# A change to a kernel

A Trainium2 kernel in raw Bass. Each change is traced through the code before it is run; then its result is given, and at the end why.

## The inputs

From the reference program:

~~~python
kernel_name = 'mk_gnn_preln_d1_gnn_r8_f48694'
_drawn_inputs = setup_inputs
def setup_inputs(seed: int=0):
    np.random.seed(seed)
    _w = jnp.asarray
    def _rec_inputs():
        import jax
        import jax.numpy as jnp
        _gk = jax.random.key(seed)
        x = -0.0003713 + 1 * jax.random.normal(jax.random.fold_in(_gk, 1), (12500, 128), jnp.float32)
        src = jax.random.randint(jax.random.fold_in(_gk, 2), (200000,), 0, 12500, jnp.int32)
        dst = jax.random.randint(jax.random.fold_in(_gk, 3), (200000,), 0, 12500, jnp.int32)
        _o = jnp.argsort(dst, stable=True)
        src = src[_o]
        dst = dst[_o]
        edge_attr_48 = -4.21973e-05 + 0.999841 * jax.random.normal(jax.random.fold_in(_gk, 11), (200000, 48), jnp.float32)
        return (x, src, dst, edge_attr_48)
    x, src, dst, edge_attr_48 = _rec_inputs()
    def _L0_gnn_setup():
        import jax, jax.numpy as jnp
        import numpy as np
        N_NODES = 12500
        N_EDGES = 200000
        NODE_DIM = 128
        EDGE_DIM = 48
        HID = 256
        OUT_DIM = 128
        IN_DIM = NODE_DIM + EDGE_DIM
        key = jax.random.key(seed)
        ks = jax.random.split(key, 10)
        def glorot(k, fan_in, fan_out):
            s = (6.0 / (fan_in + fan_out)) ** 0.5
            return jax.random.uniform(k, (fan_in, fan_out), jnp.float32, -s, s)
        return {'x': jax.random.normal(ks[0], (N_NODES, NODE_DIM), jnp.float32), 'edge_attr': jax.random.normal(ks[1], (N_EDGES, EDGE_DIM), jnp.float32), 'edge_index': jax.random.randint(ks[2], (2, N_EDGES), 0, N_NODES, jnp.int64), 'W1': glorot(ks[3], IN_DIM, HID), 'b1': jnp.zeros((HID,), jnp.float32), 'W2': glorot(ks[4], HID, HID), 'b2': jnp.zeros((HID,), jnp.float32), 'W3': glorot(ks[5], HID, OUT_DIM), 'b3': jnp.zeros((OUT_DIM,), jnp.float32)}
    _L0_gnn_all = _L0_gnn_setup()
    _L0_gnn_in = {k: v for k, v in _L0_gnn_all.items() if k in ('W1', 'b1', 'W2', 'b2', 'W3', 'b3')}
    del _L0_gnn_all
    return {'x': x, 'src': src, 'dst': dst, 'edge_attr_48': edge_attr_48, 'L0_gnn_W1': _L0_gnn_in['W1'], 'L0_gnn_b1': _L0_gnn_in['b1'], 'L0_gnn_W2': _L0_gnn_in['W2'], 'L0_gnn_b2': _L0_gnn_in['b2'], 'L0_gnn_W3': _L0_gnn_in['W3'], 'L0_gnn_b3': _L0_gnn_in['b3']}
def setup_inputs(seed=0):
    import zlib
    import numpy as np
    out = dict(_drawn_inputs(seed))
    spreads = {'L0_gnn_b1': (0.0, 0.273), 'L0_gnn_b2': (0.0, 0.1), 'L0_gnn_b3': (0.0, 0.1)}
    factors = {}
    for name, (base, spread) in spreads.items():
        noise = np.random.default_rng([zlib.crc32(name.encode()), seed]).standard_normal(out[name].shape)
        drawn = base * np.exp(spread * noise) if base else spread * noise
        out[name] = jnp.asarray(drawn.astype(out[name].dtype))
    for name, factor in factors.items():
        out[name] = (out[name] * factor).astype(out[name].dtype)
    return out
~~~

## The kernel

This version passes the check below. Parts that the changes do not touch are left out, as marked.

~~~python
from contextlib import ExitStack
import concourse.bass as bass
from concourse import mybir
ALU = mybir.AluOpType
ACT = mybir.ActivationFunctionType
AX = mybir.AxisListType
F32 = mybir.dt.float32
F32R = mybir.dt.float32r
I32 = mybir.dt.int32
def gnn_kernel(nc, x, dst, edge_attr, W1, b1, W2, b2, W3, b3, out):
    N, D = x.shape
    E, ED = edge_attr.shape
    HID = W1.shape[1]
    P = 128
    M = HID // P
    EPS = 1e-5
    PER = 4
    GROUP = P * PER
    NG = -(-E // GROUP)
    TAIL_P = (E - (NG - 1) * GROUP) // PER
    NPG = GROUP * N // E
    GPT = 14
    HALF = GPT // 2
    TILE = NPG * GPT
    TP = TILE // PER
    NT = -(-N // TILE)
    LAST_P = (N - (NT - 1) * TILE) // PER
    BANK = 512
    OVER = BANK - TILE
    WINDOW = 42
    REACH = (WINDOW - 1) / 2
    EARLY = 3
    SLACK = EARLY * NPG
    ROWS = 4
    FULL_ROWS = NG // P
    LAST_G = NG - FULL_ROWS * P
    FAR = float(1 << 20)
    ROW2 = 64
    MAGIC = 1.5 * 2.0 ** 23
    assert N * GROUP == NPG * E and E % PER == 0 and N % PER == 0
    SLOT = 16
    PAIRS = GPT // 2
    STAGED = PAIRS * WINDOW
    SHIFT = EARLY + 1
    NB = NT + 1
    assert SHIFT % 2 == 0 and NG + SHIFT > NT * GPT and NG + SHIFT <= NT * GPT + HALF
    assert WINDOW <= OVER and FULL_ROWS == ROWS - 1
    LOOP_FIRST, LOOP_END = 4, 22
    WARM0, WARM1 = 10, 6
    STEPS = NT + 2
    def groups_of(b, half):
        g0 = b * GPT - SHIFT + half * HALF
        if not isinstance(b, int):
            return g0, 0, HALF, HALF
        at = max(0, -g0)
        n = max(0, min(HALF, NG - g0))
        return g0 + at, at, n, min(n, max(at, NG - 1 - g0))
    def nodes_p(t):
        return LAST_P if isinstance(t, int) and t == NT - 1 else TP
    with ExitStack() as ctx:
        def sb(name, shape, dt=F32):
            return ctx.enter_context(nc.sbuf_tensor(name, shape, dt))
        def ps(name, shape, dt=F32):
            return ctx.enter_context(nc.psum_tensor(name, shape, dt))
        def sem(name):
            return ctx.enter_context(nc.semaphore(name))
# ... lines 67 to 72 left out
        w3 = sb("w3", [P, M, D])
        b1c = sb("b1c", [P, M])
        b2c = sb("b2c", [P, M])
        b3r = sb("b3r", [P, D])
        zeros = sb("zeros", [P, 1])
        silu_try = sb("silu_try", [P, 1])
        ident = sb("ident", [P, P])
# ... lines 80 to 97 left out
        onehot = sb("onehot", [P, 4, HALF * PER, WINDOW])
        staged = sb("staged", [ROW2 + ED, 2, PAIRS, WINDOW])
        agg_carry = sb("agg_carry", [ED, NT * TILE + OVER])
        POOL_ZEROS = 2 * TILE
        ACT_ZEROS = (POOL_ZEROS, 14 * TILE, 25 * TILE, NT * TILE + OVER)
# ... lines 103 to 111 left out
        resid = sb("resid", [P, 2, PER, D])
# ... lines 113 to 119 left out
        h1_lo = sb("h1_lo", [P, M, TILE], F32R)
        ones = resid[:, 1, 0, :]
        out_t = sb("out_t", [P, 2, PER, D])
        load_w = out_t[:, :, :, :].rearrange("p k q d -> p (k q d)")
# ... lines 124 to 128 left out
        tile_cols = xn[:, 1].rearrange("p q d -> p (q d)")[:, 0:TILE]
        tile_i = resid[:, 1].rearrange("p q d -> p (q d)")[:, 0:TILE].bitcast(I32)
        gen_raw = resid[:, 0].rearrange("p q d -> p (q d)")[:, 0:PER * ED].rearrange("p (j d) -> p j d", j=PER)
        gen_cols = sb("gen_cols", [P, PER])
        agg_ps = ps("agg_ps", [P, 2, BANK])
        tp = ps("tp", [P, BANK])
        stage = ps("stage", [P, BANK])
        z = ps("z", [P, M, BANK])
        z3 = ps("z3", [P, PER, D])
        row_banks = (z[:, 0, :], z[:, 1, :], z3[:, :, :].rearrange("p q d -> p (q d)"), tp)
        gen_row_banks = row_banks[0:FULL_ROWS] + (stage,)
        invalid_sum = z[0:1, 1, 500:502]
        def rows_turned(c, banks=row_banks):
            return banks[c][:, 0:PER * (P if c < FULL_ROWS else LAST_G)].rearrange("p (j r) -> p j r", j=PER)
        s_weights = sem("weights_loaded")
        s_const = sem("const_loaded")
        s_first = sem("first_dst_loaded")
        s_dst0 = sem("first_dst_rows_loaded")
# ... lines 147 to 156 left out
        s_relrow = sem("rel_rows_ready")
        s_relT = sem("rel_transposed")
        s_rel = sem("rel_ready")
        s_gen_rows = sem("general_rows")
        s_gen_relT = sem("general_transposed")
        s_gen_raw = sem("general_edges_loaded")
        s_gen_onehot = sem("general_onehot")
        s_gen_sum = sem("general_summed")
        s_gen_chain = sem("general_chain")
        s_carry0 = sem("carry_zeroed")
        s_carry0_act = sem("carry_zeroed_by_act")
        s_edges = [sem(f"edges_loaded{k}") for k in range(4)]
        s_onehot = sem("onehot_ready")
        s_summed = sem("half_summed")
        s_stage_clear = sem("stage_clear")
        s_staged = sem("sums_staged")
        s_placed = sem("batch_placed")
        s_closed = sem("bank_closed")
        s_clear = sem("bank_clear")
        s_agg = sem("agg_ready")
        s_agg_hi = sem("agg_hi_ready")
        s_agg_lo = sem("agg_lo_ready")
        s_w_hi = sem("weights_hi_ready")
        s_w_lo = sem("weights_lo_ready")
        s_carried = sem("overhang_carried")
        s_x = [sem(f"x_loaded{k}") for k in range(2)]
        s_stats = sem("stats_ready")
        s_mv = sem("meanvar_ready")
        s_eps = sem("vareps_ready")
        s_rstd = sem("rstd_ready")
        s_nmr = sem("minus_mean_rstd_ready")
        s_plain = sem("resid_without_b3")
        s_xn = sem("xn_ready")
        s_resid = sem("resid_ready")
        s_tp = sem("transposed")
        s_hT = sem("hT_hi_ready")
        s_hT_lo = sem("hT_lo_ready")
        s_z1 = sem("z1_ready")
        s_h1 = sem("h1_ready")
        s_h1_hi = sem("h1_hi_ready")
        s_h1_lo = sem("h1_lo_ready")
        s_z2 = sem("z2_ready")
        s_h2 = sem("h2_ready")
        s_z3 = sem("z3_ready")
        s_out = sem("out_ready")
        s_stored = [sem(f"out_stored{k}") for k in range(2)]
        block = ctx.enter_context(nc.Block())
        def wait(eng, s, count):
            if isinstance(count, int) and count <= 0:
                return
            eng.wait_ge(s, count)
        def pipeline(eng, step):
            for i in range(1, LOOP_FIRST):
                step(i, i % 2)
            with eng.Fori(LOOP_FIRST, LOOP_END, 2) as i:
                for u in range(2):
                    step(i + u, u)
            for i in range(LOOP_END, STEPS):
                step(i, i % 2)
        def where_invalid(eng, engine_type, body):
            eng.wait_ge(s_off, 1)
            _, (flag,) = nc.values_load_multi_w_load_instructions(
                any_invalid[0:1, 0:1], engines=[engine_type], min_val=0, max_val=NG,
                skip_runtime_bounds_check_because="it counts groups")
            with eng.If(flag):
                body()
        def has(i, lag, count):
            return not isinstance(i, int) or 0 <= i - lag < count
        def slot_turn(i, parity):
            return (i - parity) // 2 + 1
        @block.sync
        def _(sp):
# ... lines 229 to 232 left out
            def load_edges(i, parity, half):
                g0, at, n, full = groups_of(i, half)
                slot = 2 * parity + half
                wait(sp, s_summed, 2 * (i - 2) + half + 1)
                sp.dma_start(raw[:, slot, at:full].rearrange("p g j d -> p g (j d)"),
                             edge_attr[bass.ds(g0 * GROUP, (full - at) * GROUP), :].rearrange(
                                 "(g p j) d -> p g (j d)", p=P, j=PER)).then_inc(s_edges[slot], 16)
                if full < n:
                    sp.dma_start(raw[0:TAIL_P, slot, full].rearrange("p j d -> p (j d)"),
                                 edge_attr[E - TAIL_P * PER:E, :].rearrange(
                                     "(p j) d -> p (j d)", j=PER)).then_inc(s_edges[slot], 16)
            def load_x(t, parity):
                wait(sp, s_plain, t - 1)
                np_ = nodes_p(t)
                of = x[bass.ds(t * TILE, np_ * PER), :].rearrange("(q p) d -> p q d", q=PER)
                for a, b in ([(0, TP)] if np_ == TP else [(0, 96), (96, np_)]):
                    sp.dma_start(x_t[a:b, parity], of[a:b]).then_inc(s_x[parity], 16)
            def store(t, parity):
                sp.wait_ge(s_out, t + 1)
                np_ = nodes_p(t)
                to = out[bass.ds(t * TILE, np_ * PER), :].rearrange("(q p) d -> p q d", q=PER)
                for a, b in ([(0, TP)] if np_ == TP else [(0, 96), (96, np_)]):
                    sp.dma_start(to[a:b], out_t[a:b, parity]).then_inc(s_stored[parity], 16)
            sp.dma_start(first_i[:, 0:FULL_ROWS], rows[:, :, 0], allow_slow_non_contiguous=True).then_inc(s_first, 16)
            sp.dma_start(dst_rows[:, 0, :], rows[:, 0, :]).then_inc(s_dst0, 16)
            sp.dma_start(first_i[0:LAST_G - 1, FULL_ROWS:ROWS], last_rows[:, 0:1],
                         allow_slow_non_contiguous=True).then_inc(s_first, 16)
            sp.dma_start(first_i[LAST_G - 1:LAST_G, FULL_ROWS:ROWS],
                         dst[E - n:E - n + 1].rearrange("(r e) -> r e", r=1)).then_inc(s_first, 16)
# ... lines 262 to 275 left out
            load_edges(1, 1, 1)
            sp.dma_start(b1c[:, :], b1.rearrange("(m p) -> p m", p=P), allow_slow_non_contiguous=True).then_inc(s_const, 16)
            sp.dma_start(b2c[:, :], b2.rearrange("(m p) -> p m", p=P), allow_slow_non_contiguous=True).then_inc(s_const, 16)
            sp.dma_start(b3r[:, :], b3.rearrange("(r n) -> r n", r=1).broadcast_to([P, D])).then_inc(s_const, 16)
            sp.dma_start(w3[:, :, :], W3.rearrange("(m p) n -> p m n", p=P)).then_inc(s_const, 16)
            load_x(1, 1)
            for t in (2, 3):
                for half in range(2):
                    load_edges(t, t % 2, half)
            def general_loads():
                def load(gr, rows):
                    sp.dma_start(gen_raw[0:rows].rearrange("p j d -> p (j d)"),
                                 edge_attr[bass.ds(gr * GROUP, rows * PER), :].rearrange(
                                     "(p j) d -> p (j d)", j=PER)).then_inc(s_gen_raw, 16)
                load(0, P)
                with sp.Fori(1, NG - 1) as gr:
                    sp.wait_ge(s_gen_sum, gr * NT)
                    load(gr, P)
                sp.wait_ge(s_gen_sum, (NG - 1) * NT)
                load(NG - 1, TAIL_P)
            where_invalid(sp, mybir.EngineType.SP, general_loads)
            def step(i, parity):
                if has(i, -1, NT):
                    load_x(i + 1, 1 - parity)
                for half in range(2):
                    if has(i, -3, NT) or has(i, -3, NB) and half == 0:
                        load_edges(i + 3, 1 - parity, half)
                if has(i, 2, NT):
                    store(i - 2, parity)
# ... lines 305 to 307 left out
        WEIGHTS, CONSTS = 16 * 4, 16 * 4
        @block.gpsimd
        def _(pool):
# ... lines 311 to 325 left out
            def rstd_of(i, parity):
                np_ = nodes_p(i)
                pool.wait_ge(s_eps, i + 1)
                wait(pool, s_xn, i - 1)
                wait(pool, s_nmr, i - 1)
                pool.tensor_tensor(rstd[0:np_, parity], vareps[0:np_, :], minus_half[0:np_, :],
                                   ALU.pow).then_inc(s_rstd, 1)
            def step(i, parity):
                if has(i, -1, NT):
                    rstd_of(i + 1, 1 - parity)
# ... lines 336 to 341 left out
        def _(act):
            def clear_bank(k):
                act.activation(agg_ps[0:ED, k, :], zeros[0:ED, :].broadcast_to([ED, BANK]),
                               ACT.Copy).then_inc(s_clear, 1)
            act.wait_ge(s_pool_const, 3)
            act.activation(silu_try[:, :], zeros[:, :], ACT.Silu)
            def clear_carry(k):
                a, b = ACT_ZEROS[k:k + 2]
                act.activation(agg_carry[:, a:b], zeros[0:ED, :].broadcast_to([ED, b - a]),
                               ACT.Copy).then_inc(s_carry0_act, 1)
            def rel_of(c):
                n = P if c < FULL_ROWS else LAST_G
                act.wait_ge(s_relT, c + 1)
                act.activation(rel[:, c * P:c * P + n, :], rows_turned(c).rearrange("p j r -> p r j"),
                               ACT.Copy).then_inc(s_rel, 1)
            def stage_sums(t, parity):
                act.wait_ge(s_summed, 2 * t + 2)
                wait(act, s_placed, t - 1)
                act.activation(staged[ROW2:ROW2 + ED, parity].rearrange("d k w -> d (k w)"),
                               stage[ROW2:ROW2 + ED, 0:STAGED],
                               ACT.Copy).then_inc(s_staged, 1)
            act.activation(stage[:, :], zeros[:, :].broadcast_to([P, BANK]), ACT.Copy).then_inc(s_stage_clear, 1)
            for k in range(2):
                clear_bank(k)
            clear_carry(0)
            rel_of(0)
            clear_carry(1)
            stage_sums(0, 0)
            for c in range(1, ROWS):
                rel_of(c)
            act.wait_ge(s_weights, WEIGHTS)
            act.activation(w2_hi[:, :, :].rearrange("p m n -> p (m n)"), w2_in.rearrange("p m n -> p (m n)"),
                           ACT.Copy).then_inc(s_w_hi, 1)
            act.activation(w1x_hi[:, :], w1x_in, ACT.Copy).then_inc(s_w_hi, 1)
            act.wait_ge(s_pool_zero, 3)
            for a in (0, ROW2):
                act.activation(w1e_hi[a:a + ED, :], w1e_in[a:a + ED, :], ACT.Copy).then_inc(s_w_hi, 1)
            def normalize(i, parity):
                np_ = nodes_p(i)
                act.wait_ge(s_x[parity], 16 * slot_turn(i, parity) + (16 if np_ != TP else 0))
                act.wait_ge(s_nmr, i + 1)
                wait(act, s_tp, i - 1)
                wait(act, s_plain, i - 1)
                for q in range(PER):
                    ln = act.activation(xn[0:np_, parity, q, :], x_t[0:np_, parity, q, :], ACT.Identity,
                                        bias=nmr[0:np_, parity, q:q + 1], scale=rstd[0:np_, parity, q:q + 1])
                ln.then_inc(s_xn, 1)
            def relu(t):
                n = PER * nodes_p(t)
                act.wait_ge(s_tp, t + 1)
                wait(act, s_z1, M * t)
                act.activation(hT_hi[:, 0:n], tp[:, 0:n], ACT.Relu).then_inc(s_hT, 1)
            def split_agg(t):
                n = PER * nodes_p(t)
                act.wait_ge(s_agg, t + 1)
                wait(act, s_z1, M * t)
                act.activation(agg_hilo[0:ED, 0:n], agg[:, 0:n], ACT.Copy).then_inc(s_agg_hi, 1)
            def activate2(t):
                n = PER * nodes_p(t)
                for m in range(M):
                    act.wait_ge(s_z2, M * t + m + 1)
                    wait(act, s_z3, t)
                    act.activation(h2[:, m, 0:n], z[:, m, 0:n], ACT.Silu,
                                   bias=b2c[:, m:m + 1]).then_inc(s_h2, 1)
            def activate1(t):
                n = PER * nodes_p(t)
                for m in range(M):
                    act.wait_ge(s_z1, M * t + m + 1)
                    wait(act, s_h1_lo, M * (t - 1) + m + 1)
                    act.activation(h1[:, m, 0:n], z[:, m, 0:n], ACT.Silu,
                                   bias=b1c[:, m:m + 1]).then_inc(s_h1, 1)
                    act.wait_ge(s_h1, M * t + m + 1)
                    wait(act, s_z2, M * t)
                    act.activation(h1_hi[:, m, 0:n], h1[:, m, 0:n], ACT.Copy).then_inc(s_h1_hi, 1)
            def step(i, parity):
                if has(i, 1, NT):
                    relu(i - 1)
                if has(i, 1, NT):
                    split_agg(i - 1)
                if has(i, 1, NT - 2):
                    act.wait_ge(s_carried, i)
                    clear_bank(1 - parity)
                if has(i, 2, NT):
                    activate2(i - 2)
                if has(i, 1, NT):
                    activate1(i - 1)
                if has(i, 0, NT) and not (isinstance(i, int) and i == NT - 1):
                    normalize(i, parity)
                if has(i, -1, NB):
                    stage_sums(i + 1, 1 - parity)
                if isinstance(i, int) and i == NT - 2:
                    normalize(i + 1, 1 - parity)
            clear_carry(2)
            normalize(0, 0)
            stage_sums(1, 1)
            pipeline(act, step)
        @block.vector
        def _(dve):
            links = [0]
            def link(*together):
                links[0] += len(together)
                for ins in together:
                    ins.then_inc(s_idx, 1)
                dve.wait_ge(s_idx, links[0])
            link(*[dve.memset(tile[:, :], 0) for tile in (g["base"], farthest)])
            dve.wait_ge(s_pool_const, 2)
            link(dve.tensor_scalar(window[:, :], window_i[:, :], -REACH, None, ALU.add),
                 dve.tensor_copy(g["centre"][:, :], centre_i[:, :]))
            link(dve.tensor_scalar(g["tilet"][:, :], g["centre"][:, :], 0.5 - TILE / 2, 1.0 / TILE,
                                   ALU.add, ALU.mult))
            link(dve.tensor_scalar(g["tile"][:, :], g["tilet"][:, :], MAGIC, -MAGIC, ALU.add, ALU.add))
            link(dve.tensor_scalar(g["tile_half"][:, :], g["tile"][:, :], 0.5, -0.25, ALU.mult, ALU.add),
                 dve.tensor_scalar(g["begin"][:, :], g["tile"][:, :], float(TILE), None, ALU.mult))
            link(dve.tensor_scalar(g["pair"][:, :], g["tile_half"][:, :], MAGIC, -MAGIC, ALU.add, ALU.add),
                 dve.tensor_tensor(g["in_tile"][:, :], g["centre"][:, :], g["begin"][:, :], ALU.subtract))
            link(dve.scalar_tensor_tensor(g["parity"][:, :], g["pair"][:, :], -2.0, g["tile"][:, :],
                                          ALU.mult, ALU.add))
            link(dve.tensor_scalar(g["if_before"][:, :], g["parity"][:, :], -2.0 * BANK, float(BANK + TILE),
                                   ALU.mult, ALU.add),
                 dve.tensor_scalar(g["if_behind"][:, :], g["parity"][:, :], -2.0 * BANK, float(BANK - TILE),
                                   ALU.mult, ALU.add),
                 dve.scalar_tensor_tensor(g["at_centre"][:, :], g["parity"][:, :], float(BANK), g["in_tile"][:, :],
                                          ALU.mult, ALU.add))
            row_sets = ((P, slice(0, FULL_ROWS)), (LAST_G, slice(FULL_ROWS, ROWS)))
            dve.wait_ge(s_first, 48)
            link(*[dve.tensor_copy(g["base"][0:r, c], first_i[0:r, c]) for r, c in row_sets])
            link(dve.tensor_scalar(g["middle"][:, :], g["base"][:, :], REACH, None, ALU.add),
                 dve.tensor_tensor(g["drift"][:, :], g["base"][:, :], g["centre"][:, :], ALU.subtract),
                 dve.tensor_tensor(g["place"][:, :], g["base"][:, :], g["begin"][:, :], ALU.subtract))
            def rows_of(c):
                r = P if c < FULL_ROWS else LAST_G
                dve.tensor_scalar(rel_rows[0:r, c, :], dst_rows[0:r, c, :], g["middle"][0:r, c:c + 1], None,
                                  ALU.subtract).then_inc(s_relrow, 1)
            def reduce_of(r, c):
                return dve.tensor_reduce(farthest[0:r, c], rel_rows[0:r, c, :], AX.X, ALU.max,
                                         apply_absolute_value=True)
            dve.wait_ge(s_dst0, 16)
            link(dve.tensor_scalar(rel_rows[:, 0, :], dst_rows[:, 0, :], g["middle"][:, 0:1], None, ALU.subtract),
                 dve.scalar_tensor_tensor(g["before"][:, :], g["place"][:, :], 0.0, g["if_before"][:, :],
                                          ALU.is_lt, ALU.mult),
# ... lines 482 to 493 left out
            dve.scalar_tensor_tensor(g["placed"][:, 0:1], g["moved3"][:, 0:1], g["valid"][:, 0:1],
                                     g["at_centre"][:, 0:1], ALU.mult, ALU.add).then_inc(s_small0, 1)
            link(dve.tensor_scalar(g["far"][:, 0:1], g["valid"][:, 0:1], -FAR, FAR, ALU.mult, ALU.add))
            dve.tensor_scalar(rel_rows[:, 0, :], rel_rows[:, 0, :], g["far"][:, 0:1], None,
                              ALU.add).then_inc(s_relrow, 1)
            def load_stats(i, parity):
                np_ = nodes_p(i)
                dve.wait_ge(s_x[parity], 16 * slot_turn(i, parity) + (16 if np_ != TP else 0))
                wait(dve, s_eps, i)
                wait(dve, s_nmr, i - 1)
                for q in range(PER):
                    st = dve.bn_stats(stats[0:np_, q, :], x_t[0:np_, parity, q, :])
                st.then_inc(s_stats, 1)
            def aggregate_stats(i, parity):
                np_ = nodes_p(i)
                for q in range(PER):
                    mv = dve.bn_aggr(meanvar[0:np_, parity, q, :], stats[0:np_, q, :])
                mv.then_inc(s_mv, 1)
                dve.wait_ge(s_mv, i + 1)
                wait(dve, s_rstd, i)
                dve.tensor_scalar(vareps[0:np_, :], meanvar[0:np_, parity, :, 1], EPS, None,
                                  ALU.add).then_inc(s_eps, 1)
            def shift_of_norm(i, parity):
                np_ = nodes_p(i)
                dve.wait_ge(s_rstd, i + 1)
                wait(dve, s_xn, i - 1)
                dve.scalar_tensor_tensor(nmr[0:np_, parity], meanvar[0:np_, parity, :, 0], -1.0,
                                         rstd[0:np_, parity], ALU.mult, ALU.mult).then_inc(s_nmr, 1)
            def onehot_of(i, parity, half):
                g0, at, n, _ = groups_of(i, half)
                slot, cols_n = 2 * parity + half, (n - at) * PER
                cols = rel[:, :, :].rearrange("p g j -> p (g j)")[:, bass.ds(g0 * PER, cols_n)]
                return dve.tensor_tensor(onehot[:, slot, at * PER:n * PER, :],
                                         window[:, :].unsqueeze(1).broadcast_to([P, cols_n, WINDOW]),
                                         cols.unsqueeze(2).broadcast_to([P, cols_n, WINDOW]), ALU.is_equal)
            def make_onehot(i, parity, half):
                wait(dve, s_summed, 2 * (i - 2) + half + 1)
                onehot_of(i, parity, half).then_inc(s_onehot, 1)
            def weights_lo():
                dve.wait_ge(s_w_hi, 4)
                dve.wait_ge(s_pool_zero, 5)
                for lo, whole, hi in (
                        (w2_lo[:, :, :].rearrange("p m n -> p (m n)"), w2_in.rearrange("p m n -> p (m n)"),
                         w2_hi[:, :, :].rearrange("p m n -> p (m n)")),
                        (w1x_lo[:, :], w1x_in, w1x_hi[:, :]),
                        (w1e_lo[0:ED, :], w1e_in[0:ED, :], w1e_hi[0:ED, :])):
                    dve.tensor_tensor(lo, whole, hi.bitcast(F32), ALU.subtract).then_inc(s_w_lo, 1)
            dve.wait_ge(s_small0T, 1)
            place_row = z3[0:1, :, :].rearrange("p q d -> p (q d)")
            def offsets_into(b, first, last, many=1):
                g0 = b * GPT - SHIFT + first
                if b == 0:
                    first, last = first - SHIFT, last - SHIFT
                into = offset_row[:, b * SLOT:(b + many) * SLOT].rearrange("p (b k) -> p b k", k=SLOT)[:, :, first:last]
                return dve.tensor_copy(into, place_row[:, g0:g0 + many * (last - first)].rearrange(
                    "p (b k) -> p b k", b=many))
# ... lines 550 to 566 left out
            dve.tensor_tensor(g["placed"][:, 1:ROWS], g["chosen"][:, 1:ROWS], g["at_centre"][:, 1:ROWS],
                              ALU.add).then_inc(s_small, 1)
            make_onehot(1, 1, 0)
            load_stats(0, 0)
# ... lines 571 to 585 left out
            def general_path():
                chain = [0]
                def step_of(ins):
                    chain[0] += 1
                    ins.then_inc(s_gen_chain, 1)
                    dve.wait_ge(s_gen_chain, chain[0])
                def turn(rounds, into, shift, sign):
                    for c in range(ROWS):
                        r = P if c < FULL_ROWS else LAST_G
                        dve.tensor_scalar(rel_rows[0:r, c, :], dst_rows[0:r, c, :], shift[0:r, c:c + 1], None,
                                          sign).then_inc(s_gen_rows, 1)
                    dve.wait_ge(s_gen_relT, ROWS * (rounds + 1))
                    for c in range(ROWS):
                        r = P if c < FULL_ROWS else LAST_G
                        ins = dve.tensor_copy(into[:, c * P:c * P + r, :],
                                              rows_turned(c, gen_row_banks).rearrange("p j r -> p r j"))
                    step_of(ins)
                dve.wait_ge(s_relT, ROWS)
                step_of(dve.tensor_scalar(g["ok1"][:, :], g["valid"][:, :], FAR, None, ALU.mult))
                step_of(dve.scalar_tensor_tensor(g["shift"][:, :], g["invalid"][:, :], FAR, g["middle"][:, :],
                                                 ALU.mult, ALU.add))
                dve.wait_ge(s_pool_zero, 5)
                step_of(dve.tensor_copy(tile_cols, tile_i))
                dve.wait_ge(s_carry0, 1)
                dve.wait_ge(s_carry0_act, len(ACT_ZEROS) - 1)
                turn(0, gen_rel, g["ok1"], ALU.add)
                dve.wait_ge(s_onehot, 5)
                turn(1, rel, g["shift"], ALU.subtract)
                dve.wait_ge(s_summed, 4)
                before = chain[0]
                def group(gr):
                    dve.tensor_copy(gen_cols[:, :], gen_rel[:, bass.ds(gr, 1), :].rearrange(
                        "p g j -> p (g j)")).then_inc(s_gen_chain, 1)
                    with dve.Fori(0, NT) as n:
# ... lines 620 to 625 left out
                        into = agg_carry[0:ED, bass.ds(n * TILE, TILE)]
                        dve.tensor_tensor(into, z3[0:ED, :, :].rearrange("p q d -> p (q d)")[:, 0:TILE], into,
                                          ALU.add).then_inc(s_gen_chain, 1)
                        dve.wait_ge(s_gen_onehot, gr * NT + n + 1)
                        dve.tensor_scalar(gen_cols[:, :], gen_cols[:, :], -float(TILE), None,
                                          ALU.add).then_inc(s_gen_chain, 1)
                    dve.wait_ge(s_gen_chain, gr * (2 * NT + 1) + 2 * NT + 1 + before)
                with dve.Fori(0, NG) as gr:
                    group(gr)
            where_invalid(dve, mybir.EngineType.DVE, general_path)
            def carry_over(t, parity):
                n = PER * nodes_p(t)
                dve.wait_ge(s_closed, t + 1)
                dve.wait_ge(s_carry0, 1)
                dve.wait_ge(s_carry0_act, len(ACT_ZEROS) - 1)
                wait(dve, s_carried, t)
                wait(dve, s_agg_lo, t)
                dve.tensor_tensor(agg[:, 0:n], agg_ps[0:ED, parity, 0:n],
                                  agg_carry[:, bass.ds(t * TILE, n)], ALU.add).then_inc(s_agg, 1)
                if has(t, 0, NT - 1):
                    over = agg_carry[:, bass.ds((t + 1) * TILE, OVER)]
                    dve.tensor_tensor(over, agg_ps[0:ED, parity, TILE:BANK], over,
                                      ALU.add).then_inc(s_carried, 1)
            def agg_lo(t):
                n = PER * nodes_p(t)
                dve.wait_ge(s_agg_hi, t + 1)
                dve.tensor_tensor(agg_hilo[ROW2:ROW2 + ED, 0:n], agg[:, 0:n], agg_hilo[0:ED, 0:n].bitcast(F32),
                                  ALU.subtract).then_inc(s_agg_lo, 1)
            def relu_lo(t):
                n = PER * nodes_p(t)
                dve.wait_ge(s_hT, t + 1)
                wait(dve, s_z1, M * t)
                dve.scalar_tensor_tensor(hT_lo[:, 0:n], tp[:, 0:n], 0.0, hT_hi[:, 0:n].bitcast(F32),
                                         ALU.max, ALU.subtract).then_inc(s_hT_lo, 1)
            def h1_lo_part(t, m):
                n = PER * nodes_p(t)
                dve.wait_ge(s_h1_hi, M * t + m + 1)
                wait(dve, s_z2, M * t)
                dve.tensor_tensor(h1_lo[:, m, 0:n], h1[:, m, 0:n], h1_hi[:, m, 0:n].bitcast(F32),
                                  ALU.subtract).then_inc(s_h1_lo, 1)
            def add_x(t, parity):
                np_ = nodes_p(t)
                dve.wait_ge(s_xn, t + 1)
                wait(dve, s_out, t - 1)
                dve.scalar_tensor_tensor(resid[0:np_, parity].rearrange("p q d -> p (q d)"),
                                         xn[0:np_, parity].rearrange("p q d -> p (q d)"), 0.0,
                                         x_t[0:np_, parity].rearrange("p q d -> p (q d)"),
                                         ALU.max, ALU.add).then_inc(s_plain, 1)
            def add_b3(t, parity):
                np_ = nodes_p(t)
                dve.wait_ge(s_plain, t + 1)
                if isinstance(t, int) and t == 0:
                    dve.wait_ge(s_const, CONSTS)
                dve.tensor_tensor(resid[0:np_, parity], resid[0:np_, parity],
                                  b3r[0:np_, :].unsqueeze(1).broadcast_to([np_, PER, D]),
                                  ALU.add).then_inc(s_resid, 1)
            def finish(t, parity):
                np_ = nodes_p(t)
                dve.wait_ge(s_z3, t + 1)
                dve.wait_ge(s_resid, t + 1)
                wait(dve, s_stored[parity], 16 * (slot_turn(t, parity) - 1))
                dve.tensor_tensor(out_t[0:np_, parity], z3[0:np_, :, :], resid[0:np_, parity],
                                  ALU.add).then_inc(s_out, 1)
            def step(i, parity):
                if has(i, 1, NT):
                    first = isinstance(i, int) and i == 1
                    if not first:
                        add_x(i - 1, 1 - parity)
                    carry_over(i - 1, 1 - parity)
                    relu_lo(i - 1)
                    agg_lo(i - 1)
                    if first:
                        make_onehot(2, 0, 1)
                        shift_of_norm(1, 1)
                        add_x(0, 0)
                if has(i, -2, NB):
                    make_onehot(i + 2, parity, 0)
                if has(i, -1, NT):
                    load_stats(i + 1, 1 - parity)
                    dve.wait_ge(s_stats, i + 2)
                if has(i, 1, NT):
                    add_b3(i - 1, 1 - parity)
                if has(i, -1, NT):
                    aggregate_stats(i + 1, 1 - parity)
                if has(i, 1, NT):
                    h1_lo_part(i - 1, 0)
                    h1_lo_part(i - 1, 1)
                if has(i, -2, NT):
                    make_onehot(i + 2, parity, 1)
                if has(i, -1, NT):
                    shift_of_norm(i + 1, 1 - parity)
                if has(i, 2, NT):
                    finish(i - 2, parity)
            pipeline(dve, step)
        @block.tensor
        def _(pe):
            pe.wait_ge(s_pool_const, 6)
            n_groups = [P] * FULL_ROWS + [LAST_G]
            def turn_rows(c):
                r = n_groups[c]
                pe.wait_ge(s_relrow, c + 1)
                for j in range(PER):
                    tr = pe.transpose(rows_turned(c)[:, j, :],
                                      rel_rows[0:r, c, :].rearrange("r (p j) -> r j p", j=PER)[:, j, :],
                                      ident[0:r, 0:r])
                tr.then_inc(s_relT, 1)
            for _ in range(WARM0):
                pe.matmul(tp[:, 0:P], ident[:, :], ident[:, :], start=True, stop=True)
            pe.wait_ge(s_small0, 1)
            pe.matmul(z3[0:1, 0, :], g["placed"][:, 0:1], ident[:, :], start=True, stop=True).then_inc(s_small0T, 1)
            turn_rows(0)
            for k in range(WARM1):
                pe.matmul(tp[:, 0:P], ident[:, :], ident[:, :], start=True, stop=True)
            def general_path():
                pe.wait_ge(s_staged, 2)
                for rounds in range(2):
                    for c, r in enumerate(n_groups):
                        pe.wait_ge(s_gen_rows, ROWS * rounds + c + 1)
                        for j in range(PER):
                            tr = pe.transpose(rows_turned(c, gen_row_banks)[:, j, :],
                                              rel_rows[0:r, c, :].rearrange("r (p j) -> r j p", j=PER)[:, j, :],
                                              ident[0:r, 0:r])
                        tr.then_inc(s_gen_relT, 1)
                def group(gr, rows):
                    with pe.Fori(0, NT) as n:
                        pe.wait_ge(s_gen_raw, (gr + 1) * 16)
                        pe.wait_ge(s_gen_onehot, gr * NT + n + 1)
                        for j in range(PER):
                            mm = pe.matmul(z3[0:ED, :, :].rearrange("p q d -> p (q d)")[:, 0:TILE],
                                           gen_raw[0:rows, j, :], gen_onehot[0:rows, j, :],
                                           start=(j == 0), stop=(j == PER - 1))
                        mm.then_inc(s_gen_sum, 1)
# ... lines 758 to 760 left out
            def batch_of(b):
                if not isinstance(b, int):
                    return 0, GPT
                return (SHIFT if b == 0 else 0), min(GPT, NG + SHIFT - b * GPT)
            def offsets_of(b):
                first, last = batch_of(b)
                _, offsets = nc.values_load_multi_w_load_instructions(
                    offset_row[0:1, bass.ds(b * SLOT, last - first)], engines=[mybir.EngineType.PE],
                    min_val=0, max_val=2 * BANK - WINDOW,
                    skip_runtime_bounds_check_because="valid groups lie within SLACK of their tile")
                return offsets
            banks = agg_ps[:, :, :].rearrange("p k n -> p (k n)")
            pe.wait_ge(s_clear, 2)
            def sum_tile(b, parity, offsets):
                first, last = batch_of(b)
                wait(pe, s_staged, b)
                wait(pe, s_clear, min(b + 1, NT) if isinstance(b, int) else b + 1)
                for k in range(first, last, 2):
                    for half in range(2):
                        if k <= half * HALF <= k + 1 or k == first and half == 0:
                            if half * HALF < last:
                                _, _, n, full = groups_of(b, half)
                                slot = 2 * parity + half
                                pe.wait_ge(s_edges[slot], 16 * slot_turn(b, parity) + (16 if full < n else 0))
                                pe.wait_ge(s_onehot, 2 * b + half + 1)
                    for j in range(PER):
                        for side in range(min(2, last - k)):
                            half, at = divmod(k + side, HALF)
                            rows = P if at < groups_of(b, half)[3] else TAIL_P
                            edges = raw[0:rows, 2 * parity + half, at, j, :]
                            into = onehot[0:rows, 2 * parity + half, at * PER + j, :]
                            if side == 0:
                                mm = pe.matmul(banks[0:ED, bass.ds(offsets[k - first], WINDOW)], edges, into,
                                               start=False, stop=True, skip_group_check=True, tile_position=(0, 0))
                            else:
                                pair = k // 2
                                mm = pe.matmul(stage[ROW2:ROW2 + ED, pair * WINDOW:(pair + 1) * WINDOW], edges, into,
                                               start=(k == first and j == 0), stop=True, skip_group_check=True,
                                               tile_position=(0, ROW2))
                            if k + side == HALF - 1 and j == PER - 1:
                                mm.then_inc(s_summed, 1)
                mm.then_inc(s_summed, 1 if last > HALF else 2)
            def place_batch(b, parity, offsets):
                first, last = batch_of(b)
                odd = range(first + 1, last, 2)
                pe.wait_ge(s_staged, b + 1)
                for k in odd:
                    mm = pe.matmul(banks[0:ED, bass.ds(offsets[k - first], WINDOW)], ident[0:ROW2 + ED, ROW2:ROW2 + ED],
                                   staged[:, parity, k // 2, :], start=False, stop=True, skip_group_check=True)
                    if k == min(odd[-1], 2 * EARLY - 1) and has(b, 1, NB):
                        mm.then_inc(s_closed, 1)
                if has(b, 0, NT):
                    mm.then_inc(s_placed, 1)
            def transposes(t, parity):
                np_ = nodes_p(t)
                pe.wait_ge(s_xn, t + 1)
                wait(pe, s_hT_lo, t)
                for q in range(PER):
                    tr = pe.transpose(tp[:, q * np_:(q + 1) * np_], xn[0:np_, parity, q, :],
                                      ident[0:np_, 0:np_])
                tr.then_inc(s_tp, 1)
            def layer1(t):
                n = PER * nodes_p(t)
                pe.wait_ge(s_hT_lo, t + 1)
                if isinstance(t, int) and t == 0:
                    pe.wait_ge(s_w_lo, 3)
                    pe.wait_ge(s_w_hi, 4)
                    pe.wait_ge(s_weights, WEIGHTS)
                    pe.wait_ge(s_const, CONSTS)
                for m in range(M):
                    cols = slice(m * P, (m + 1) * P)
                    wait(pe, s_h2, M * (t - 1) + m + 1)
                    pe.matmul(z[:, m, 0:n], w1x_hi[:, cols], hT_hi[:, 0:n], start=True, stop=False)
                    pe.matmul(z[:, m, 0:n], w1x_lo[:, cols], hT_hi[:, 0:n], start=False, stop=False)
                    pe.matmul(z[:, m, 0:n], w1x_hi[:, cols], hT_lo[:, 0:n], start=False, stop=False)
                    if m == 0:
                        pe.wait_ge(s_agg_lo, t + 1)
                    pe.matmul(z[:, m, 0:n], w1e_hi[:, cols], agg_hilo[:, 0:n], start=False, stop=False)
                    pe.matmul(z[:, m, 0:n], w1e_lo[:, cols], agg_hilo[:, 0:n],
                              start=False, stop=True).then_inc(s_z1, 1)
            def layer2(t, b):
                n = PER * nodes_p(t)
                pe.wait_ge(s_h1, M * t + M)
                offsets = None
                for m in range(M):
                    if m > 0 and b is not None:
                        offsets = offsets_of(b)
                    cols = slice(m * P, (m + 1) * P)
                    for k in range(M):
                        pe.wait_ge(s_h1_hi, M * t + k + 1)
                        pe.matmul(z[:, m, 0:n], w2_hi[:, k, cols], h1_hi[:, k, 0:n], start=(k == 0), stop=False)
                        pe.matmul(z[:, m, 0:n], w2_lo[:, k, cols], h1_hi[:, k, 0:n], start=False, stop=False)
                    for k in range(M):
                        pe.wait_ge(s_h1_lo, M * t + k + 1)
                        mm = pe.matmul(z[:, m, 0:n], w2_hi[:, k, cols], h1_lo[:, k, 0:n],
                                       start=False, stop=(k == M - 1))
                    mm.then_inc(s_z2, 1)
                return offsets
            def layer3(t):
                np_ = nodes_p(t)
                wait(pe, s_out, t)
                pe.wait_ge(s_h2, M * t + M)
                for q in range(PER):
                    for k in range(M):
                        mm = pe.matmul(z3[0:np_, q, :], h2[:, k, q * np_:(q + 1) * np_],
                                       w3[:, k, :], start=(k == 0), stop=(k == M - 1))
                mm.then_inc(s_z3, 1)
            def step(i, parity):
                if has(i, 2, NT):
                    offsets = layer2(i - 2, i + 1 if has(i, -1, NB) else None)
                elif has(i, -1, NB):
                    offsets = offsets_of(i + 1)
                if has(i, 1, NT):
                    layer1(i - 1)
                if has(i, -1, NB):
                    sum_tile(i + 1, 1 - parity, offsets)
                if has(i, 2, NT):
                    layer3(i - 2)
                if has(i, 0, NT):
                    transposes(i, parity)
                if has(i, -1, NB):
                    place_batch(i + 1, 1 - parity, offsets)
            pe.wait_ge(s_stage_clear, 1)
            pe.wait_ge(s_off0, 1)
            offsets = offsets_of(0)
            sum_tile(0, 0, offsets)
            for c in range(1, ROWS):
                turn_rows(c)
            pe.wait_ge(s_pool_zero, 4)
            place_batch(0, 0, offsets)
            offsets = offsets_of(1)
            pe.wait_ge(s_small, 1)
            pe.wait_ge(s_rel, ROWS)
            for c in range(1, ROWS):
                pe.matmul(z3[0:1, c, :], g["placed"][:, c:c + 1], ident[:, :], start=True, stop=True)
            for c in range(FULL_ROWS):
                pe.matmul(invalid_sum[:, 0:1], g["invalid"][:, c:c + 1], one[:, :],
                          start=(c == 0), stop=(c == FULL_ROWS - 1))
            pe.matmul(invalid_sum[:, 1:2], g["invalid"][0:LAST_G, FULL_ROWS:ROWS], one[0:LAST_G, :],
                      start=True, stop=True, skip_group_check=True).then_inc(s_smallT, 1)
            sum_tile(1, 1, offsets)
            where_invalid(pe, mybir.EngineType.PE, general_path)
            transposes(0, 0)
            place_batch(1, 1, offsets)
            pipeline(pe, step)
_INS = ["x", "dst", "edge_attr_48", "L0_gnn_W1", "L0_gnn_b1", "L0_gnn_W2", "L0_gnn_b2", "L0_gnn_W3", "L0_gnn_b3"]
def kernel(**inputs):
    import numpy as _np
    import concourse.bacc as _bacc
    from concourse import mybir as _mybir
    from concourse.bass_utils import run_bass_kernel_spmd as _run
    nc = _bacc.Bacc("TRN2", target_bir_lowering=False, num_devices=1)
    arrays, args = {}, []
    for name in _INS:
        a = _np.ascontiguousarray(inputs[name])
        arrays[f"in_{name}_dram"] = a
        args.append(nc.dram_tensor(f"in_{name}_dram", a.shape, _mybir.dt.from_np(a.dtype), kind="ExternalInput").ap())
    out = nc.dram_tensor("out_0_dram", inputs["x"].shape, _mybir.dt.float32, kind="ExternalOutput").ap()
    gnn_kernel(nc, *args, out)
    r = _run(nc, [arrays], core_ids=[0])
    return r.results[0]["out_0_dram"]
~~~

## The check

Each version is built for the chip and then run in the instruction-level simulator with its race detector on. The run must end, and the outputs must be finite and agree with the reference within bounds. A version can fail by a data race, a semaphore race, a deadlock, NaN or inf, wrong values, a read of memory that it has not written, or a refusal by the build. The simulator fills memory that was never written with NaN and refuses most reads of bytes that still belong to an earlier tile.

## Change 1, to the kernel above

~~~diff
--- before.py
+++ after.py
@@ -187,7 +187,8 @@
         s_nmr = sem("minus_mean_rstd_ready")
         s_plain = sem("resid_without_b3")
         s_xn = sem("xn_ready")
-        s_resid = sem("resid_ready")
+        s_begun = sem("z3_written_whole")
+        s_seeded = sem("z3_holds_b3")
         s_tp = sem("transposed")
         s_hT = sem("hT_hi_ready")
         s_hT_lo = sem("hT_lo_ready")
@@ -396,6 +397,12 @@
                 act.wait_ge(s_agg, t + 1)
                 wait(act, s_z1, M * t)
                 act.activation(agg_hilo[0:ED, 0:n], agg[:, 0:n], ACT.Copy).then_inc(s_agg_hi, 1)
+            def seed_b3(t):
+                np_ = nodes_p(t)
+                act.wait_ge(s_begun, 1)
+                wait(act, s_out, t)
+                act.activation(z3[0:np_, :, :], b3r[0:np_, :].unsqueeze(1).broadcast_to([np_, PER, D]),
+                               ACT.Copy).then_inc(s_seeded, 1)
             def activate2(t):
                 n = PER * nodes_p(t)
                 for m in range(M):
@@ -403,6 +410,8 @@
                     wait(act, s_z3, t)
                     act.activation(h2[:, m, 0:n], z[:, m, 0:n], ACT.Silu,
                                    bias=b2c[:, m:m + 1]).then_inc(s_h2, 1)
+                    if m == 0:
+                        seed_b3(t)
             def activate1(t):
                 n = PER * nodes_p(t)
                 for m in range(M):
@@ -671,18 +680,10 @@
                                          xn[0:np_, parity].rearrange("p q d -> p (q d)"), 0.0,
                                          x_t[0:np_, parity].rearrange("p q d -> p (q d)"),
                                          ALU.max, ALU.add).then_inc(s_plain, 1)
-            def add_b3(t, parity):
-                np_ = nodes_p(t)
-                dve.wait_ge(s_plain, t + 1)
-                if isinstance(t, int) and t == 0:
-                    dve.wait_ge(s_const, CONSTS)
-                dve.tensor_tensor(resid[0:np_, parity], resid[0:np_, parity],
-                                  b3r[0:np_, :].unsqueeze(1).broadcast_to([np_, PER, D]),
-                                  ALU.add).then_inc(s_resid, 1)
             def finish(t, parity):
                 np_ = nodes_p(t)
                 dve.wait_ge(s_z3, t + 1)
-                dve.wait_ge(s_resid, t + 1)
+                dve.wait_ge(s_plain, t + 1)
                 wait(dve, s_stored[parity], 16 * (slot_turn(t, parity) - 1))
                 dve.tensor_tensor(out_t[0:np_, parity], z3[0:np_, :, :], resid[0:np_, parity],
                                   ALU.add).then_inc(s_out, 1)
@@ -704,11 +705,10 @@
                     load_stats(i + 1, 1 - parity)
                     dve.wait_ge(s_stats, i + 2)
                 if has(i, 1, NT):
-                    add_b3(i - 1, 1 - parity)
+                    h1_lo_part(i - 1, 0)
                 if has(i, -1, NT):
                     aggregate_stats(i + 1, 1 - parity)
                 if has(i, 1, NT):
-                    h1_lo_part(i - 1, 0)
                     h1_lo_part(i - 1, 1)
                 if has(i, -2, NT):
                     make_onehot(i + 2, parity, 1)
@@ -858,12 +858,12 @@
                 return offsets
             def layer3(t):
                 np_ = nodes_p(t)
-                wait(pe, s_out, t)
+                pe.wait_ge(s_seeded, t + 1)
                 pe.wait_ge(s_h2, M * t + M)
                 for q in range(PER):
                     for k in range(M):
                         mm = pe.matmul(z3[0:np_, q, :], h2[:, k, q * np_:(q + 1) * np_],
-                                       w3[:, k, :], start=(k == 0), stop=(k == M - 1))
+                                       w3[:, k, :], start=False, stop=(k == M - 1), skip_group_check=True)
                 mm.then_inc(s_z3, 1)
             def step(i, parity):
                 if has(i, 2, NT):
@@ -901,6 +901,9 @@
             sum_tile(1, 1, offsets)
             where_invalid(pe, mybir.EngineType.PE, general_path)
             transposes(0, 0)
+            pe.matmul(z3[:, :, :].rearrange("p q d -> p (q d)"), ident[:, :],
+                      onehot[:, 0, :, :].rearrange("p e w -> p (e w)")[:, 0:PER * D],
+                      start=True, stop=True).then_inc(s_begun, 1)
             place_batch(1, 1, offsets)
             pipeline(pe, step)
 _INS = ["x", "dst", "edge_attr_48", "L0_gnn_W1", "L0_gnn_b1", "L0_gnn_W2", "L0_gnn_b2", "L0_gnn_W3", "L0_gnn_b3"]
~~~

### Trace

1. Hunks, in order.
 - Semaphores: `s_resid` is removed; `s_begun` and `s_seeded` are added.
 - ACT: `seed_b3(t)` writes `z3[0:np_]` from `b3r`. It waits on `s_begun` and `s_out`, and increments `s_seeded`. `activate2` calls it after m == 0.
 - DVE: `add_b3` is removed, with its waits on `s_plain` and `s_const`. `finish` now waits on `s_plain` instead of `s_resid`.
 - DVE step: `h1_lo_part(i - 1, 0)` moves ahead of `aggregate_stats`.
 - PE `layer3`: the wait on `s_out` becomes `s_seeded >= t + 1`, and all matmuls use `start=False`.
 - PE prologue: a new matmul writes all of `z3` from `ident` and the first 512 columns of `onehot` slot 0, `start=True`, and increments `s_begun`.

2. Constants. NPG = 512*12500/200000 = 32, TILE = 448, TP = 112 and NT = 28. LAST_P = (12500 - 27*448)/4 = 101. GPT = 14, HALF = 7, SHIFT = 4, and NG = 391. One `onehot` slot holds 28 entries of 42 columns, 1176 fp32 values. `z3` is 4*128 = 512 fp32, one bank.

3. Does the accumulation in `layer3` find its written bits set? The new matmul covers 128 partitions by 512 columns with `start=True`, so every bit of the bank is set. The Trainium skill (PSUM) says that ScalarE writes neither set nor clear the bits, and that a matmul without `first_mm` adds where the bit is set. After the prologue no printed matmul uses `start=True` on `z3`; `tp`, `z` and `stage` are other tensors, and z3 fills its bank. The seed is therefore added to, for 112 rows and for the last tile's 101. The skill's warning that only a zero seed is safe concerns unknown bits; here they are known, provided that the opening matmul runs first, which `act.wait_ge(s_begun, 1)` enforces.

4. Is `b3r` loaded when ACT reads it? The wait on CONSTS left DVE, but `layer1(0)` still has `pe.wait_ge(s_const, CONSTS)`. `activate2(0)` waits on `s_z2 >= 1`, which PE raises in `layer2(0)` after `layer1(0)`. The seed follows that wait. All four constant loads are covered by the count 64.

5. Order on `z3` in the loop.
 - t = 0: the seed waits for `s_begun`; `layer3(0)` waits for `s_seeded >= 1`; `finish(0)` waits for `s_z3 >= 1`.
 - t = 10: the seed waits for `s_out >= 10`, which is `finish(9)` done reading; `layer3(10)` waits for `s_seeded >= 11`, which also carries the old `s_out` condition.
 - t = 27: the same chain, with 101 partitions.
 No ACT, PE or DVE access overlaps another here. The seed's operands are fp32, SBUF to PSUM, legal for ACT.

6. Can the seed cause a cycle? At ACT step i = t + 2 it waits for `finish(t-1)`, the last call of DVE step t + 1. That needs `layer3(t-1)` in PE step t + 1, which needs the seed of t - 1 in ACT step t + 1. Other waits of DVE step t + 1, such as `s_h1_hi` for tile t, need ACT step t + 1 only. PE's `sum_tile(t+2)` before `layer3(t-1)` needs `s_staged >= t + 2` from ACT step t, and `s_clear >= t + 3` from the clear in ACT step t + 1, ahead of its `activate2`. Everything points backwards, so no cycle forms.

7. Does the moved `h1_lo_part(i-1, 0)` block `aggregate_stats(i+1)` badly? It waits for ACT's `activate1(i-1)`, issued before `normalize(i)` in the same step. `activate1` depends on `s_z1` and earlier DVE work, not on statistics of tile i + 1. The move closes.

8. Is `resid` safe without `add_b3`? `finish(t)` waits for `s_plain >= t + 1`, the increment of the `add_x` that writes it, and `add_x(t)` waits for `s_out >= t - 1`, so the buffer of two tiles earlier is free. The sum is the same apart from rounding order.

9. Who writes the 512 columns that the opening matmul reads? Columns 0..511 are entries 0..11 and part of entry 12. For batch 0, half 0, `groups_of` gives at = 4, n = 7, and `onehot_of` writes `at * PER:n * PER`, entries 16..27. So batch 0 leaves every column that is read unwritten. Slot 0 is `2 * parity + half` with parity 0, half 0, so batch 1 uses slots 2 and 3. The first writer of entries 0..12 is batch 2, `make_onehot(2, 0, 0)`.

10. When does that happen? `pipeline` begins at i = 1, which makes batch 3; the `first` branch makes only `make_onehot(2, 0, 1)`. So `make_onehot(2, 0, 0)` lies in the DVE prologue lines left out, ahead of `general_path`, whose `dve.wait_ge(s_onehot, 5)` fits: batches 0 and 1 give four increments and this gives the fifth.

11. Does PE wait for it? Printed waits before the new matmul: `sum_tile(1, 1)` waits at most for `s_onehot >= 2*1 + 1 + 1 = 4`. `where_invalid` waits for `s_off >= 1`. `transposes(0, 0)` waits for `s_xn >= 1`, and behind it `s_nmr >= 1`. `place_batch(1, ...)` waits only afterwards. None of these names the fifth increment. `s_onehot >= 5` is first waited for by PE in `sum_tile(2)`, in pipeline step 1, after the matmul.

12. Could `s_off` or `s_nmr` cover it indirectly? They would only if DVE raised them after `make_onehot(2, 0, 0)`. Those lines are left out. Tile 0's shift of norm and the offsets are needed earlier by PE and ACT, and `make_onehot(2, 0, 0)` needs only `s_summed >= 1`; the printed lines give no order. The later overwrite is safe: `make_onehot(4, 0, 0)` waits for `s_summed >= 5`, which PE raises after the matmul.

13. Does `z3` hold anything else then? The row of offsets is read by DVE before `s_off` as far as the names show, and PE waits for `s_off`. The general branch is a runtime `If`, partly left out.

14. Weighing. The accumulation, seed, constants and progress hold. The exposed place is the opening matmul's read of `onehot` slot 0 against the DVE write of batch 2, with PE having waited only to 4. Since `sum_tile(1)` is long, the write probably lands in time, so the forecast is an unordered pair reported as a data race rather than a read of unwritten bytes. A hidden order in the omitted lines would let it pass.

Verdict before the run: it fails with a data race (chance of passing: 36 in 100).

### Result

The version failed with a data race.

~~~text
RaceCondition: Single-core race (core 0)
READ(onehot) without proper synchronization with prior op WRITE(onehot) which is DVE instruction #66, but this READ is only synchronized with DVE instructions through #62.
Prior Instruction I-994 : DVE TensorTensor wait:S[half_summed]>=1 out=[dt.float32@onehot_set:[[4704, 128], [1, 1176]]] in=[dt.float32@window_set:[[42, 128], [0, 28], [1, 42]], dt.float32@rel_set+96:[[1564, 128], [1, 28], [0, 42]]] op=AluOpType.is_equal  update:S[onehot_ready]++1
Current Instruction I-2105 :  PE Matmult out=[dt.float32@z3_set:[[512, 128], [1, 512]]] in=[dt.float32@onehot_set:[[4704, 128], [1, 512]], dt.float32@ident_set:[[128, 128], [1, 128]]] start_tensor_calc=True stop_tensor_calc=True tile_size=(128, 128) tile_position=(0, 0)  update:S[z3_written_whole]++1
~~~

## Trying a fix

Steps 9 to 11 found it: I-2105 reads `onehot` slot 0 behind DVE #62, while I-994 (#66) is `make_onehot(2, 0, 0)`, the fifth increment. PE must wait for 5. Inside `layer1(0)`, `s_hT_lo` also puts the opening write behind the general path's last `z3` read.

~~~diff
--- before.py
+++ after.py
@@ -828,4 +828,8 @@
                     pe.wait_ge(s_weights, WEIGHTS)
                     pe.wait_ge(s_const, CONSTS)
+                    pe.wait_ge(s_onehot, 5)
+                    pe.matmul(z3[:, :, :].rearrange("p q d -> p (q d)"), ident[:, :],
+                              onehot[:, 0, :, :].rearrange("p e w -> p (e w)")[:, 0:PER * D],
+                              start=True, stop=True).then_inc(s_begun, 1)
                 for m in range(M):
                     cols = slice(m * P, (m + 1) * P)
@@ -902,7 +906,4 @@
             where_invalid(pe, mybir.EngineType.PE, general_path)
             transposes(0, 0)
-            pe.matmul(z3[:, :, :].rearrange("p q d -> p (q d)"), ident[:, :],
-                      onehot[:, 0, :, :].rearrange("p e w -> p (e w)")[:, 0:PER * D],
-                      start=True, stop=True).then_inc(s_begun, 1)
             place_batch(1, 1, offsets)
             pipeline(pe, step)
~~~

The read now follows the fifth `s_onehot` increment, and `make_onehot(4, 0, 0)` still waits for a later PE sum. DVE makes batch 2's first half before its pipeline, so the wait adds no cycle; `s_begun` still precedes the first seed in ACT step 2. A fault hidden behind the first, in the seeded accumulation or the bounds, is the remaining risk, and a modest one. Chance of passing: 85 in 100.

The patched version passed the check.

The run confirms that the opening matmul in `layer1(0)` is free of the race and that the seeded sums pass; the patched version was not run on a chip. It cures the fault, but "PE must wait for 5" is too strong: `s_hT_lo >= 1` there already follows every prologue `make_onehot` in DVE's order. The matmul's early start is given up. The general-path gain was not tested alone. The call `make_onehot(2, 0, 0)` lies in lines left out; its place ahead of DVE's pipeline is inferred, because no printed call in the pipeline makes that half.

## Why change 1 failed

An engine's own order does not order another engine, so a reader on another engine needs a wait or a barrier that covers the last writer. `sum_tile`, a PE reader of `onehot` before the change, waits for `s_onehot >= 2 * b + half + 1`.

On a chip an early read is likely harmless: the written bits are set whatever the product, and `seed_b3` overwrites each row that `finish` reads, so the finding is likely the checker's only.

The trace in hindsight. Steps 9 to 11 decided it, and they hold. The message settles the doubt of step 12: neither `s_off` nor `s_nmr` covers the write. "The write probably lands in time" in step 14 was a guess; the message does call the write the prior op. Step 13 left the general branch unweighed: as far as printed, PE did not wait for DVE's last read of `z3` there before the opening matmul. In the patched version `s_hT_lo` gives that order.

To carry over. When an added instruction reads a buffer, even one borrowed only to set written bits, find each write by another engine to exactly the columns it reads and the wait, direct or through a chain of waits, that orders the two; an operand already settled, such as `ident` here, avoids the question.
